# A change to a kernel

A Trainium2 kernel in raw Bass. Each change is traced through the code before it is run; then its result is given, and at the end why.

## The inputs

From the reference program:

~~~python
kernel_name = 'mk_recurrent_d1_jaxref_r8_073b31'
_drawn_inputs = setup_inputs
def setup_inputs(seed: int=0):
    np.random.seed(seed)
    _w = jnp.asarray
    def _L0_attn_setup():
        import jax, jax.numpy as jnp
        import numpy as np
        D_MODEL = 256
        NHEAD = 16
        LN_EPS = 1e-05
        key = jax.random.key(seed)
        ks = jax.random.split(key, 6)
        scale = 1.0 / np.sqrt(D_MODEL)
        return {'x': jax.random.normal(ks[0], (4, 512, D_MODEL), dtype=jnp.float32), 'Wq': jax.random.normal(ks[1], (D_MODEL, D_MODEL), dtype=jnp.float32) * scale, 'Wv': jax.random.normal(ks[2], (D_MODEL, D_MODEL), dtype=jnp.float32) * scale, 'Wg': jax.random.normal(ks[3], (D_MODEL, D_MODEL), dtype=jnp.float32) * scale, 'Wo': jax.random.normal(ks[4], (D_MODEL, D_MODEL), dtype=jnp.float32) * scale, 'beta': jnp.full((NHEAD,), -0.2, dtype=jnp.float32), 'ln_g': jnp.ones((D_MODEL,), dtype=jnp.float32), 'ln_b': jnp.zeros((D_MODEL,), dtype=jnp.float32)}
    _L0_attn_in = _L0_attn_setup()
    def _L0_ffn_setup():
        import jax, jax.numpy as jnp
        import numpy as np
        NUM_EXPERTS = 8
        TOP_K = 2
        key = jax.random.key(seed)
        ks = jax.random.split(key, 5)
        B, L, D, H = (2, 256, 256, 512)
        return {'layer_input': jax.random.normal(ks[0], (B, L, D), jnp.float32), 'router_weight': jax.random.normal(ks[1], (NUM_EXPERTS, D), jnp.float32) * 0.02, 'w_in': jax.random.normal(ks[2], (NUM_EXPERTS, 2 * H, D), jnp.float32) * 0.02, 'w_out': jax.random.normal(ks[3], (NUM_EXPERTS, D, H), jnp.float32) * 0.02, 'bias': jax.random.normal(ks[4], (D,), jnp.float32) * 0.02}
    _L0_ffn_in = _L0_ffn_setup()
    _d = {'L0_attn_x': _L0_attn_in['x'], 'L0_attn_Wq': _L0_attn_in['Wq'], 'L0_attn_Wv': _L0_attn_in['Wv'], 'L0_attn_Wg': _L0_attn_in['Wg'], 'L0_attn_Wo': _L0_attn_in['Wo'], 'L0_attn_beta': _L0_attn_in['beta'], 'L0_attn_ln_g': _L0_attn_in['ln_g'], 'L0_attn_ln_b': _L0_attn_in['ln_b'], 'L0_ffn_router_weight': _L0_ffn_in['router_weight'], 'L0_ffn_w_in': _L0_ffn_in['w_in'], 'L0_ffn_w_out': _L0_ffn_in['w_out'], 'L0_ffn_bias': _L0_ffn_in['bias']}
    _x0 = _d['L0_attn_x']
    _d['L0_attn_x'] = jax.random.normal(jax.random.fold_in(jax.random.key(seed), 1), (8, 512, 256), dtype=_x0.dtype)
    del _x0
    return _d
def setup_inputs(seed=0):
    import zlib
    import numpy as np
    out = dict(_drawn_inputs(seed))
    spreads = {'L0_attn_beta': (-0.20000000298023224, 0.6),
     'L0_attn_ln_g': (1.0, 0.6),
     'L0_attn_ln_b': (0.0, 0.8)}
    factors = {'L0_attn_Wq': 6.976,
     'L0_attn_Wv': 6.883,
     'L0_attn_Wg': 7.312,
     'L0_attn_Wo': 6.877,
     'L0_ffn_router_weight': 8.0,
     'L0_ffn_w_in': 8.0,
     'L0_ffn_w_out': 8.0,
     'L0_ffn_bias': 37.82}
    for name, (base, spread) in spreads.items():
        noise = np.random.default_rng([zlib.crc32(name.encode()), seed]).standard_normal(out[name].shape)
        drawn = base * np.exp(spread * noise) if base else spread * noise
        out[name] = jnp.asarray(drawn.astype(out[name].dtype))
    for name, factor in factors.items():
        out[name] = (out[name] * factor).astype(out[name].dtype)
    return out
~~~

## The kernel

This version passes the check below. Parts that the changes do not touch are left out, as marked.

~~~python
from contextlib import ExitStack
import numpy as np
import concourse.bass as bass
from concourse import mybir
F32, F16, I32 = mybir.dt.float32, mybir.dt.float16, mybir.dt.int32
ALU, ACT, AX = mybir.AluOpType, mybir.ActivationFunctionType, mybir.AxisListType
P = 128
B, S, D = 8, 512, 256
T = B * S
NT = T // P
KD = D // P
TPC = S // P
CH = B
NH = 16
E, HID, TOPK = 8, 512, 2
KH = HID // P
BLOCK = 256
SB = BLOCK // P
PAIRS = TOPK * T // BLOCK
SINGLES = E - 1
BLOCKS = PAIRS + SINGLES
UNIT_ROWS = P
LIST = PAIRS + E
REGION = T + BLOCK
SLOTS = E * REGION + BLOCK
META = 4
ROW = D + META
EW = KD * 2 * HID + KH * D
W_CHUNKS = CH - 2
PIECES = 4
PIECE = E * EW // (W_CHUNKS * PIECES)
STAGES = 4
X_EARLY = 7
AHEAD = 4
GROUPS = 2
GT = NT // GROUPS
GC = CH // GROUPS
WSCALE = 16.0
EPS = 1e-5
MASKED = -3.0e38
ROWS_OUT = T + P
N_SCATTERS = TOPK * NT
SCATTERS_FIRST = 14
SCATTERS_IN = (9, 9, 8, 8, 8, 8, 0, 0)
POOL_ADDS = (1, 3, 5)
def repeat(eng, peeled, end, stride, body):
    for i in range(0, peeled, stride):
        body(i)
    with eng.Fori(peeled, end - stride + 1, stride) as i:
        body(i)
def units(b):
    return SB if not isinstance(b, int) or b < PAIRS else 1
def units_before(b, i):
    if not isinstance(b, int):
        return b if i == 0 else b - 1
    return sum(units(a) for a in range(i, b, 2))
def units_upto(b, i):
    if not isinstance(b, int):
        return b + 2 if i == 0 else b + 1
    return sum(units(a) for a in range(i, b + 1, 2))
def scatters_other(b, i):
    if not isinstance(b, int):
        return b if i == 0 else b + 1
    return sum(units(a) for a in range(1 - i, b, 2))
def build(nc, x, wq, wv, wg, wo, beta, ln_g, ln_b, router, w_exp, bias, out):
    ctx = ExitStack()
    with ctx:
        def sb(name, shape, dt=F32):
            return ctx.enter_context(nc.sbuf_tensor(name, shape, dt))
        def sem(name):
            return ctx.enter_context(nc.semaphore(name))
        slots_dram = nc.dram_tensor("slots_dram", (SLOTS, ROW), F32).ap()
        y_dram = nc.dram_tensor("y_dram", (ROWS_OUT, D), F32).ap()
# ... lines 74 to 77 left out
        rows_raw = sb("rows_raw", [P, NT * ROW])
# ... lines 79 to 82 left out
        WORK = 5 * KD * S + STAGES * PIECE
# ... lines 84 to 114 left out
        ys = [part(rows_raw, SB * D).rearrange("p (s d) -> p s d", d=D) for _ in range(2)]
        is_first, gate_c, dest_f = [[part(rows_raw, SB) for _ in range(2)] for _ in range(3)]
        dest = [part(rows_raw, SB).bitcast(I32) for _ in range(2)]
        one_in = part(rows_raw, SINGLES * META).rearrange("p (n r) -> p n r", r=META)
        one_first, one_gate = [part(rows_raw, SINGLES) for _ in range(2)]
        one_dest = part(rows_raw, SINGLES).bitcast(I32)
# ... lines 121 to 123 left out
        res = [part(w_raw, TPC * D).rearrange("p (t d) -> p t d", t=TPC) for _ in range(CH)]
# ... lines 125 to 169 left out
        blk_e = sb("blk_e", [P, BLOCKS])
        blk_off = sb("blk_off", [1, BLOCKS], I32)
        blk_row = sb("blk_row", [1, BLOCKS], I32)
        pos_i = [sb(f"pos_i{c}", [P, NT], I32) for c in range(TOPK)]
        bankA, bankB, bankC, bankD = [
            ctx.enter_context(nc.psum_tensor(f"bank{n}", [P, 2, 512], F32)) for n in "ABCD"]
        AB = [bankA, bankB]
# ... lines 177 to 179 left out
        def silu_ps(c):
            return (bankA, bankB, bankC, bankD)[c % 4]
        def gt_ps(i):
            return AB[i][:, 0, :].rearrange("p (m n) -> p m n", m=KH)
        def flat(a):
            return a.rearrange("p m n -> p (m n)")
        x_loaded = [sem(f"x_loaded{i}") for i in range(2)]
# ... lines 187 to 189 left out
        consts, pool_step = sem("consts"), sem("pool_step")
# ... lines 191 to 207 left out
        x_early_loaded, x_late_loaded = sem("x_early_loaded"), sem("x_late_loaded")
        slot_loaded = [sem(f"slot_loaded{i}") for i in range(2)]
        meta_loaded, xt_loaded = [[sem(f"{n}{i}") for i in range(2)] for n in ("meta_loaded", "xt_loaded")]
        slot_hi_ready, slot_lo_ready, h_ps, y_ps, y_sb = map(
            sem, ("slot_hi_ready", "slot_lo_ready", "h_ps", "y_ps", "y_sb"))
        sil_ready, g_ready, g_hi_ready, g_split = map(
            sem, ("sil_ready", "g_ready", "g_hi_ready", "g_split"))
        one_h_ps, one_sil, one_g, one_gt_ps, one_g_hi, one_split = map(
            sem, ("one_h_ps", "one_sil", "one_g", "one_gt_ps", "one_g_hi", "one_split"))
        meta_ready, one_meta_loaded, one_meta_ready, dest_ready = map(
            sem, ("meta_ready", "one_meta_loaded", "one_meta_ready", "dest_ready"))
        y_scattered = [sem(f"y_scattered{i}") for i in range(2)]
        y_loaded = [sem(f"y_loaded{c}") for c in range(CH)]
        moe_silu, gated, dve_added, pool_added = map(sem, ("moe_silu", "gated", "dve_added", "pool_added"))
# ... lines 222 to 229 left out
        def _(sp):
# ... lines 231 to 259 left out
            sp.wait_ge(pads_filled, 16 * (E + 1))
            sp.wait_ge(rows_scattered, 16 * N_SCATTERS)
            def load_slots(b, i):
                row = sp.value_load(blk_row[0:1, bass.ds(b, 1)], min_val=0, max_val=E * REGION // P)
                sp.dma_start(slot_in[i][:, 0:units(b), :], slots_v[:, bass.ds(row, units(b)), 0:D])\
                  .then_inc(slot_loaded[i], 16)
            def load_meta(b, i):
                if not isinstance(b, int) or b >= 2:
                    sp.wait_ge(meta_ready, b - 1)
                row = sp.value_load(blk_row[0:1, bass.ds(b, 1)], min_val=0, max_val=E * REGION // P)
                sp.dma_start(meta_in[i], slots_v[:, bass.ds(row, SB), D:ROW]).then_inc(meta_loaded[i], 16)
            def transpose_slots(b, i):
                sp.wait_ge(slot_lo_ready, b + 1)
                if isinstance(b, int) and b >= PAIRS + 2:
                    sp.wait_ge(one_h_ps, b - PAIRS - 1)
                elif not isinstance(b, int) or b >= 2:
                    sp.wait_ge(h_ps, b * 2 - 2)
                if not isinstance(b, int) or 2 <= b < BLOCKS - 2:
                    load_slots(b + 2, i)
                for s in range(units(b)):
                    sp.dma_start_transpose(xT[i][:, :, s * P:s * P + P],
                                           split16[i][:, s, :, :].rearrange("p h d -> p (h d)"))\
                      .then_inc(xt_loaded[i], 16)
# ... lines 283 to 289 left out
                load_meta(b, b)
            def next_slots(b, i):
                transpose_slots(b, i)
                if not isinstance(b, int) or 3 <= b < PAIRS + 1:
                    load_meta(b - 1, 1 - i)
            def two(b):
                next_slots(b, 0)
                next_slots(b + 1, 1)
                for c in range(b - 2, min(b, X_EARLY)) if isinstance(b, int) and b >= 2 else ():
                    if c == 0:
                        sp.wait_ge(w_lo_ready, W_CHUNKS * PIECES)
                        sp.wait_ge(o_ps, CH)
                    tiles = slice(c * TPC, (c + 1) * TPC)
                    sp.dma_start(x_early[:, tiles, :].rearrange("p t d -> p (t d)"), x_again[:, c, :])\
                      .then_inc(x_early_loaded, 16)
                for n in range(b - 2, min(b, SINGLES)) if isinstance(b, int) else ():
                    row = sp.value_load(blk_row[0:1, PAIRS + n:PAIRS + n + 1], min_val=0,
                                        max_val=E * REGION // P)
                    sp.dma_start(one_in[:, n:n + 1, :], slots_v[:, bass.ds(row, 1), D:ROW])\
                      .then_inc(one_meta_loaded, 16)
            for b in range(2, X_EARLY + 3, 2):
                two(b)
            with sp.Fori(X_EARLY + 3, PAIRS - 3, 2) as b:
                two(b)
            for b in range(PAIRS - 2, BLOCKS):
                next_slots(b, b % 2)
            sp.wait_ge(y_ps, BLOCKS)
            sp.dma_start(flat(x_late), x_again[:, X_EARLY, :]).then_inc(x_late_loaded, 16)
            for i in range(2):
                sp.wait_ge(y_scattered[i], 16 * units_before(BLOCKS, i))
# ... lines 320 to 330 left out
        def _(pool):
# ... lines 332 to 398 left out
                done = end
            n_meta = n[0]
            def meta(b, i, first):
                pool.wait_ge(meta_loaded[i], b * 8 + 16 if i == 0 else b * 8 + 8)
                if not first:
                    pool.wait_ge(y_sb, b - 1)
                e_b = blk_e[:, bass.ds(b, 1)].to_broadcast([P, SB])
                pool.tensor_tensor(is_first[i][:, :], meta_in[i][:, :, 0], e_b, ALU.subtract)\
                    .then_inc(pool_step, 1)
                pool.wait_ge(pool_step, b * 3 + n_meta + 1)
                pool.tensor_tensor(spare[:, i:i + 1], spare[:, 6:7], spare[:, 6:7], ALU.add)
                pool.tensor_scalar(is_first[i][:, :], is_first[i][:, :], 0.0, None, ALU.is_equal)\
                    .then_inc(pool_step, 1)
                pool.wait_ge(pool_step, b * 3 + n_meta + 2)
                pool.tensor_tensor(gate_c[i][:, :], meta_in[i][:, :, 1], is_first[i][:, :], ALU.mult)\
                    .then_inc(pool_step, 1)
                pool.wait_ge(pool_step, b * 3 + n_meta + 3)
                pool.tensor_tensor(gate_c[i][:, :], gate_c[i][:, :], meta_in[i][:, :, 2], ALU.add)
                pool.tensor_copy(dest_f[i][:, :], meta_in[i][:, :, 3]).then_inc(meta_ready, 1)
            def meta_ones():
                pool.wait_ge(one_meta_loaded, 16 * SINGLES)
                before = n_meta + 3 * PAIRS
                pool.tensor_tensor(one_first, one_in[:, :, 0], blk_e[:, PAIRS:BLOCKS], ALU.subtract)\
                    .then_inc(pool_step, 1)
                pool.wait_ge(pool_step, before + 1)
                pool.tensor_scalar(one_first, one_first, 0.0, None, ALU.is_equal).then_inc(pool_step, 1)
                pool.wait_ge(pool_step, before + 2)
                pool.tensor_tensor(one_gate, one_in[:, :, 1], one_first, ALU.mult).then_inc(pool_step, 1)
                pool.wait_ge(pool_step, before + 3)
                pool.tensor_tensor(one_gate, one_gate, one_in[:, :, 2], ALU.add)
                pool.tensor_copy(one_dest, one_in[:, :, 3]).then_inc(one_meta_ready, 1)
            def scatter_y(b, i, first=False):
                ones = isinstance(b, int) and b >= PAIRS
                pool.wait_ge(y_sb, b + 1)
                if first:
                    pool.wait_ge(y_started, 16 * (NT // (2 * TPC) + 1))
                else:
                    pool.wait_ge(y_scattered[1 - i], 16 * scatters_other(b, i))
                if not ones:
                    pool.wait_ge(meta_ready, b + 1)
                    if not isinstance(b, int) or b >= 2:
                        pool.wait_ge(y_scattered[i], 16 * units_before(b, i))
                    pool.tensor_tensor(spare[:, 2 + i:3 + i], spare[:, 6:7], spare[:, 6:7], ALU.add)
                    pool.tensor_copy(dest[i][:, :], dest_f[i][:, :]).then_inc(dest_ready, 1)
                    pool.wait_ge(dest_ready, b + 1)
                    pool.tensor_tensor(behind_cast[:, i:i + 1], spare[:, 6:7], spare[:, 6:7], ALU.add)
                for s in range(units(b)):
                    to = one_dest[:, b - PAIRS:b - PAIRS + 1] if ones else dest[i][:, s:s + 1]
                    pool.indirect_dma_start(
                        out=y_dram, out_offset=bass.IndirectOffsetOnAxis(to, 0),
                        in_=ys[i][:, s, :], in_offset=None, bounds_check=ROWS_OUT - 1,
                        oob_is_err=True, compute_op=ALU.add).then_inc(y_scattered[i], 16)
            pool.wait_ge(rows_scattered, 16 * N_SCATTERS)
            meta(0, 0, True)
            meta(1, 1, True)
            scatter_y(0, 0, True)
            with pool.Fori(2, PAIRS - 1, 2) as b:
                meta(b, 0, False)
                scatter_y(b - 1, 1)
                meta(b + 1, 1, False)
                scatter_y(b, 0)
            meta_ones()
            scatter_y(PAIRS - 1, 1)
            pool.wait_ge(one_meta_ready, 1)
            for b in range(PAIRS, BLOCKS):
                scatter_y(b, b % 2)
            for c in POOL_ADDS:
                pool.wait_ge(x_early_loaded, 16 * X_EARLY)
                pool.wait_ge(gated, c + 1)
                pool.tensor_tensor(flat(res[c]), flat(res[c]), flat(x_of(c)), ALU.add).then_inc(pool_added, 1)
        @block.scalar
        def _(act):
            act.dma_start(rt_st[:, :, :], router).then_inc(rt_loaded, 16)
# ... lines 472 to 528 left out
            def keep_s(c):
                act.wait_ge(o_ps, c)
                act.activation(s_all[:, bass.ds(c * TPC - TPC, TPC), :].rearrange("p t d -> p (t d)"),
                               bankC[:, :, :].rearrange("p a b -> p (a b)"), ACT.Copy,
                               scale=1.0 / WSCALE).then_inc(s_ready, 1)
            def recur(c, convert=True, last=False):
                later = not isinstance(c, int) or c >= 1
                if last:
                    act.wait_ge(rows_scattered, 16 * N_SCATTERS)
                    high_slots(0, 0)
                    high_slots(1, 1)
                if later:
                    affine(c)
                    split_p(c)
                act.wait_ge(g_ps, c + 1)
                if later:
                    act.wait_ge(p_ready, KD * c)
                act.activation(gate, bankC[:, :, :], ACT.Silu, scale=1.0 / WSCALE).then_inc(gate_ready, 1)
                for i in range(PIECES if convert else 0):
                    convert_w(c, i)
                act.wait_ge(y_rstd, c + 1)
                if later:
                    act.wait_ge(zt_ps, c)
                for j in range(TPC):
                    last = act.activation(z[:, j, :], bankD[:, j // 2, j % 2 * D:j % 2 * D + D],
                                          ACT.Identity, bias=stat[0][:, 2, j:j + 1],
                                          scale=stat[0][:, 1, j:j + 1])
                last.then_inc(z_ready, 1)
                if later:
                    keep_s(c)
            def high_slots(b, i):
                act.wait_ge(slot_loaded[i], b * 8 + 16 if i == 0 else b * 8 + 8)
                if not isinstance(b, int) or b >= 2:
                    act.wait_ge(xt_loaded[i], 16 * units_before(b, i))
                act.activation(split16[i][:, 0:units(b), 0, :], slot_in[i][:, 0:units(b), :], ACT.Copy)\
                   .then_inc(slot_hi_ready, 1)
            def half(b, i, j, before):
                n = units(b) * P
                act.wait_ge(h_ps, b * 2 + j + 1)
                if before >= 1:
                    act.wait_ge(g_ready, b * 2 - 1 + j)
                act.activation(sil[j][:, :, 0:n], AB[j][:, :, 0:n], ACT.Silu,
                               scale=1.0 / WSCALE).then_inc(sil_ready, 1)
                act.wait_ge(g_ready, b * 2 + j + 1)
                if before >= 2:
                    act.wait_ge(y_ps, b - 1)
                act.activation(g_hi[i][:, 2 * j:2 * j + 2, 0:n], g32[j][:, :, 0:n], ACT.Copy)\
                   .then_inc(g_hi_ready, 1)
            def halves(b, i, before):
                half(b, i, 0, before)
                if not isinstance(b, int) or b + 2 < BLOCKS:
                    high_slots(b + 2, i)
                half(b, i, 1, before)
# ... lines 582 to 590 left out
            half(1, 1, 1, 1)
            high_slots(3, 1)
            keep_s(CH)
            with act.Fori(2, PAIRS - 3, 2) as b:
                halves(b, 0, 2)
                halves(b + 1, 1, 2)
            for b in range(PAIRS - 2, PAIRS):
                halves(b, b % 2, 2)
            for n in range(SINGLES):
                b, i = PAIRS + n, (PAIRS + n) % 2
                act.wait_ge(one_h_ps, n + 1)
                if n < 2:
                    act.wait_ge(g_ready, 2 * PAIRS - 1 + n)
                else:
                    act.wait_ge(one_g, n - 1)
                act.activation(flat(sil[i]), AB[i][:, 0, :], ACT.Silu, scale=1.0 / WSCALE).then_inc(one_sil, 1)
                if n < SINGLES - 2:
                    high_slots(b + 2, i)
                act.wait_ge(one_gt_ps, n + 1)
                act.wait_ge(y_ps, b - 1)
                act.activation(g_hi[i][:, :, 0:P], gt_ps(i), ACT.Copy).then_inc(one_g_hi, 1)
            for c in range(CH):
                act.wait_ge(y_loaded[c], 16)
                if c - 4 in POOL_ADDS:
                    act.wait_ge(gated, c - 3)
# ... lines 616 to 619 left out
        def _(dve):
# ... lines 621 to 772 left out
            def recur(c, convert=True, final=False):
                states, _, _, _ = early_buffers
                later = not isinstance(c, int) or c >= 1
                dve.wait_ge(v_ps, c + 1)
                if later:
                    dve.wait_ge(yt_ps, c)
                for m in range(KD):
                    last = dve.tensor_tensor_scan(states[:, m, :], cols[:, 3, m:m + 1].to_broadcast([P, S]),
                                                  bankA[:, m, :], 0.0, ALU.mult, ALU.add)
                last.then_inc(states_ready, 1)
                if not later:
                    count(1)
                    count_blocks()
                for i in range(PIECES if convert else 0):
                    dve.wait_ge(w_hi_ready, (c - 1) * PIECES + (i + 1))
                    piece = bass.ds(((c - 1) * PIECES + i) * PIECE, PIECE)
                    dve.scalar_tensor_tensor(w_lo[:, piece], wst[:, i % STAGES, :], WSCALE, w_hi[:, piece],
                                             ALU.mult, ALU.subtract).then_inc(w_lo_ready, 1)
                dve.wait_ge(q_ps, c + 1)
                dve.wait_ge(states_ready, c + 1)
                dve.scalar_tensor_tensor(states, bankB[:, :, :], 1.0 / WSCALE ** 2, states,
                                         ALU.mult, ALU.mult).then_inc(prod_ready, 1)
                if final:
                    dve.wait_ge(rows_scattered, 16 * N_SCATTERS)
                    low_slots(0, 0)
                    low_slots(1, 1)
                if later:
                    times_gate(c)
                    low_p(c)
                else:
                    place(1)
                dve.wait_ge(yt_ps, c + 1)
                if later:
                    dve.wait_ge(y_var, c)
                else:
                    dve.wait_ge(x_var, CH)
                for j in range(TPC):
                    last = dve.bn_stats(bn[0][:, j, :], bankD[:, j // 2, j % 2 * D:j % 2 * D + D])
                last.then_inc(ybn_done, 1)
                dve.wait_ge(ybn_done, c + 1)
                if later:
                    dve.wait_ge(y_rstd, c)
                dve.memset(spare[:, 4:5], 0.0)
                for j in range(TPC):
                    last = dve.bn_aggr(mv[0][:, j, :], bn[0][:, j, :])
                last.then_inc(yaggr_done, 1)
                dve.wait_ge(yaggr_done, c + 1)
                dve.wait_ge(z_ready, c) if later else dve.wait_ge(x_norm, CH)
                dve.tensor_scalar(stat[0][:, 2, :], mv[0][:, :, 0], -1.0, None, ALU.mult)
                dve.tensor_scalar(stat[0][:, 0, :], mv[0][:, :, 1], EPS, None, ALU.add).then_inc(y_var, 1)
                if isinstance(c, int) and c == 1:
                    list_blocks()
# ... lines 825 to 837 left out
            def low_slots(b, i):
                dve.wait_ge(slot_hi_ready, b + 1)
                dve.tensor_tensor(split16[i][:, 0:units(b), 1, :], slot_in[i][:, 0:units(b), :],
                                  split16[i][:, 0:units(b), 0, :], ALU.subtract).then_inc(slot_lo_ready, 1)
# ... lines 842 to 845 left out
            recur(CH - 1, False, final=True)
            def half(b, i, j):
                n = units(b) * P
                dve.wait_ge(sil_ready, b * 2 + j + 1)
                dve.scalar_tensor_tensor(g32[j][:, :, 0:n], sil[j][:, :, 0:n], 1.0 / WSCALE,
                                         AB[j][:, :, BLOCK:BLOCK + n],
                                         ALU.mult, ALU.mult).then_inc(g_ready, 1)
                dve.wait_ge(g_hi_ready, b * 2 + j + 1)
                dve.tensor_tensor(g_lo[i][:, 2 * j:2 * j + 2, 0:n], g32[j][:, :, 0:n],
                                  g_hi[i][:, 2 * j:2 * j + 2, 0:n], ALU.subtract).then_inc(g_split, 1)
            def gate_y(b, i, first):
                dve.wait_ge(y_ps, b + 1)
                ones = isinstance(b, int) and b >= PAIRS
                if ones:
                    dve.wait_ge(one_meta_ready, 1)
                else:
                    dve.wait_ge(meta_ready, b + 1)
                if not first:
                    dve.wait_ge(y_scattered[i], 16 * units_before(b, i))
                gates = one_gate[:, b - PAIRS:b - PAIRS + 1] if ones else gate_c[i]
                for s in range(units(b)):
                    last = dve.tensor_scalar(ys[i][:, s, :], bankD[:, i, s * D:s * D + D],
                                             gates[:, s:s + 1], None, ALU.mult)
                last.then_inc(y_sb, 1)
            def halves(b, i):
                half(b, i, 0)
                if not isinstance(b, int) or b + 2 < BLOCKS:
                    low_slots(b + 2, i)
                half(b, i, 1)
# ... lines 875 to 880 left out
            half(1, 1, 1)
            low_slots(3, 1)
            gate_y(0, 0, True)
            with dve.Fori(2, PAIRS - 3, 2) as b:
                halves(b, 0)
                gate_y(b - 1, 1, False)
                halves(b + 1, 1)
                gate_y(b, 0, False)
            for b in range(PAIRS - 2, PAIRS):
                halves(b, b % 2)
                gate_y(b - 1, (b - 1) % 2, False)
            for n in range(SINGLES):
                b, i = PAIRS + n, (PAIRS + n) % 2
                dve.wait_ge(one_sil, n + 1)
                if n >= 2:
                    dve.wait_ge(one_gt_ps, n - 1)
                dve.scalar_tensor_tensor(flat(g32[i]), flat(sil[i]), 1.0 / WSCALE, AB[i][:, 1, :],
                                         ALU.mult, ALU.mult).then_inc(one_g, 1)
                if n < SINGLES - 2:
                    low_slots(b + 2, i)
                gate_y(b - 1, 1 - i, False)
                dve.wait_ge(one_g_hi, n + 1)
                dve.tensor_tensor(g_lo[i][:, :, 0:P], gt_ps(i), g_hi[i][:, :, 0:P], ALU.subtract)\
                   .then_inc(one_split, 1)
            gate_y(BLOCKS - 1, (BLOCKS - 1) % 2, False)
            def finish(c):
                dve.wait_ge(moe_silu, c + 1)
                dve.wait_ge(s_ready, CH)
# ... lines 909 to 924 left out
        def _(pe):
            def three(out_ap, pairs, hi_l, lo_l, hi_r, lo_r):
                todo = [(a(k), b(k)) for k in pairs for a, b in ((hi_l, hi_r), (hi_l, lo_r), (lo_l, hi_r))]
                for n, (lhsT, rhs) in enumerate(todo):
                    last = pe.matmul(out_ap, lhsT, rhs, start=(n == 0), stop=(n == len(todo) - 1))
                return last
# ... lines 931 to 996 left out
            def recur(c, last=False):
                states, _, _, _ = early_buffers
                later = not isinstance(c, int) or c >= 1
                if later:
                    pe.wait_ge(prod_ready, c)
                project(bankB, 0, c).then_inc(q_ps, 1)
                if later:
                    transpose_z(c)
                if not isinstance(c, int) or c >= 2:
                    pe.wait_ge(s_ready, c - 1)
                if later:
                    project(bankC, 2, c).then_inc(g_ps, 1)
                pe.wait_ge(prod_ready, c + 1)
                if later:
                    pe.wait_ge(w_ready, KD * c)
                for j in range(TPC):
                    for m in range(KD):
                        y_t = pe.transpose(bankD[:, j // 2, j % 2 * D + m * P:j % 2 * D + m * P + P],
                                            states[:, m, j * P:j * P + P], ident32[:, :])
                y_t.then_inc(yt_ps, 1)
                if not last:
                    pe.wait_ge(states_ready, c + 1)
                    project(bankA, 1, c + 1).then_inc(v_ps, 1)
                if later:
                    pe.wait_ge(gate_ready, c + 1)
                    project_out(c)
            project(bankA, 1, 0).then_inc(v_ps, 1)
            count_ranks(1)
            repeat(pe, 1, CH - 1, 1, recur)
            recur(CH - 1, last=True)
            def weights_at(b):
                return pe.value_load(blk_off[0:1, bass.ds(b, 1)], min_val=0, max_val=(E - 1) * EW)
            def slots_here(b, i):
                pe.wait_ge(xt_loaded[i], 16 * units_upto(b, i))
            def hidden(b, i, j, off, first):
                if not first:
                    pe.wait_ge(g_ready, b * 2 - 1 + j)
                for m in (2 * j, 2 * j + 1):
                    for half in range(2):
                        col = half * HID + m * P
                        last = three(AB[j][:, m % 2, half * BLOCK:half * BLOCK + units(b) * P], range(KD),
                                     lambda k: w_hi[:, bass.ds(off + (k * 2 * HID + col), P)],
                                     lambda k: w_lo[:, bass.ds(off + (k * 2 * HID + col), P)],
                                     lambda k: xT[i][:, k, 0:units(b) * P],
                                     lambda k: xT[i][:, KD + k, 0:units(b) * P])
                last.then_inc(h_ps, 1)
            def outputs(b, i, off, first):
                if isinstance(b, int) and b >= PAIRS:
                    pe.wait_ge(one_split, b - PAIRS + 1)
                else:
                    pe.wait_ge(g_split, b * 2 + 2)
                if first:
                    pe.wait_ge(w_ready, KD * CH)
                else:
                    pe.wait_ge(y_sb, b - 1)
                for s in range(units(b)):
                    last = three(bankD[:, i, s * D:s * D + D], range(KH),
                                 lambda k: g_hi[i][:, k, s * P:s * P + P],
                                 lambda k: g_lo[i][:, k, s * P:s * P + P],
                                 lambda k: w_hi[:, bass.ds(off + (KD * 2 * HID + k * D), D)],
                                 lambda k: w_lo[:, bass.ds(off + (KD * 2 * HID + k * D), D)])
                last.then_inc(y_ps, 1)
            def one_block(b, i):
                off = weights_at(b)
                slots_here(b, i)
                hidden(b, i, 0, off, False)
                hidden(b, i, 1, off, False)
                outputs(b - 1, 1 - i, weights_at(b - 1), False)
# ... lines 1065 to 1075 left out
                outputs(0, 0, weights_at(0), True)
                project_out(CH)
            first_blocks()
            with pe.Fori(2, PAIRS - 3, 2) as b:
                one_block(b, 0)
                one_block(b + 1, 1)
            for b in range(PAIRS - 2, PAIRS):
                one_block(b, b % 2)
            def row_hidden(n, i, off):
                if n < 2:
                    pe.wait_ge(g_ready, 2 * PAIRS - 1 + n)
                else:
                    pe.wait_ge(one_split, n - 1)
                for half in range(2):
                    last = three(AB[i][:, half, :], range(KD),
                                 lambda k: xT[i][:, k, 0:P],
                                 lambda k: xT[i][:, KD + k, 0:P],
                                 lambda k: w_hi[:, bass.ds(off + (k * 2 * HID + half * HID), HID)],
                                 lambda k: w_lo[:, bass.ds(off + (k * 2 * HID + half * HID), HID)])
                last.then_inc(one_h_ps, 1)
            def transpose_g(n, i):
                pe.wait_ge(one_g, n + 1)
                for k in range(KH):
                    last = pe.transpose(gt_ps(i)[:, k, :], flat(g32[i])[:, k * P:k * P + P], ident32[:, :])
                last.then_inc(one_gt_ps, 1)
            off_before, off = weights_at(PAIRS - 1), weights_at(PAIRS)
            for n in range(SINGLES):
                b, i = PAIRS + n, (PAIRS + n) % 2
                slots_here(b, i)
                row_hidden(n, i, off)
                outputs(b - 1, 1 - i, off_before, False)
                off_before = off
                if n < SINGLES - 1:
                    off = weights_at(b + 1)
                transpose_g(n, i)
            outputs(BLOCKS - 1, (BLOCKS - 1) % 2, off_before, False)
_OUT_SHAPE = (B, S, D)
def kernel(L0_attn_x, L0_attn_Wq, L0_attn_Wv, L0_attn_Wg, L0_attn_Wo, L0_attn_beta, L0_attn_ln_g,
           L0_attn_ln_b, L0_ffn_router_weight, L0_ffn_w_in, L0_ffn_w_out, L0_ffn_bias):
# ... lines 1115 to 1135 left out
    args = [nc.dram_tensor(k, v.shape, mybir.dt.from_np(v.dtype), kind="ExternalInput").ap()
            for k, v in arrays.items()]
    out = nc.dram_tensor("out", (T, D), F32, kind="ExternalOutput").ap()
# ... lines 1139 to 1142 left out
~~~

## The check

Each version is built for the chip and then run in the instruction-level simulator with its race detector on. The run must end, and the outputs must be finite and agree with the reference within bounds. A version can fail by a data race, a semaphore race, a deadlock, NaN or inf, wrong values, a read of memory that it has not written, or a refusal by the build. The simulator fills memory that was never written with NaN and refuses most reads of bytes that still belong to an earlier tile. The race detector takes semaphore waits and drains, with what follows from them, as order. Queue order serves between TensorE's matmuls and transposes, except in the row-tile case below; on another engine it does not order a compute instruction's write after an earlier compute instruction's read, whatever the distance. It also counts as data races, when nothing orders them, two engines on one PSUM bank and 32-partition quadrant, reads included; two matmuls from different row tiles of one tiling mode into one bank and quadrant; and two Pool instructions in which different Q7 cores both read or both write the same 16 partitions, the cores being counted from each operand's start partition. A wait on an engine's compute instruction covers its earlier compute instructions. Most reads of SBUF or PSUM bytes last written under another tensor's name are refused, padding included.

## Change 1, to the kernel above

~~~diff
--- before.py
+++ after.py
@@ -19,6 +19,9 @@
 PAIRS = TOPK * T // BLOCK
 SINGLES = E - 1
 BLOCKS = PAIRS + SINGLES
+LATE_PAIRS = 4
+FIRST_ONE = PAIRS - LATE_PAIRS
+PAST_ONES = FIRST_ONE + SINGLES
 UNIT_ROWS = P
 LIST = PAIRS + E
 REGION = T + BLOCK
@@ -48,8 +51,22 @@
         body(i)
     with eng.Fori(peeled, end - stride + 1, stride) as i:
         body(i)
+def is_one(b):
+    return isinstance(b, int) and FIRST_ONE <= b < PAST_ONES
 def units(b):
-    return SB if not isinstance(b, int) or b < PAIRS else 1
+    return 1 if is_one(b) else SB
+def pair_no(b):
+    return b - SINGLES if isinstance(b, int) and b >= PAST_ONES else b
+def listed(b):
+    return PAIRS + b - FIRST_ONE if is_one(b) else pair_no(b)
+def pair_two_back(b):
+    if isinstance(b, int) and b in (PAST_ONES, PAST_ONES + 1):
+        return FIRST_ONE - 1 - (FIRST_ONE - 1 - b) % 2
+    return b - 2
+def metas_upto(b, i):
+    if not isinstance(b, int):
+        return (b * 8 + 16) if i == 0 else (b * 8 + 8)
+    return 16 * sum(not is_one(a) for a in range(i, b + 1, 2))
 def units_before(b, i):
     if not isinstance(b, int):
         return b if i == 0 else b - 1
@@ -180,7 +197,7 @@
         def silu_ps(c):
             return (bankA, bankB, bankC, bankD)[c % 4]
         def gt_ps(i):
-            return AB[i][:, 0, :].rearrange("p (m n) -> p m n", m=KH)
+            return bankC[:, i, :].rearrange("p (m n) -> p m n", m=KH)
         def flat(a):
             return a.rearrange("p m n -> p (m n)")
         x_loaded = [sem(f"x_loaded{i}") for i in range(2)]
@@ -260,20 +277,22 @@
             sp.wait_ge(pads_filled, 16 * (E + 1))
             sp.wait_ge(rows_scattered, 16 * N_SCATTERS)
             def load_slots(b, i):
-                row = sp.value_load(blk_row[0:1, bass.ds(b, 1)], min_val=0, max_val=E * REGION // P)
+                row = sp.value_load(blk_row[0:1, bass.ds(listed(b), 1)], min_val=0, max_val=E * REGION // P)
                 sp.dma_start(slot_in[i][:, 0:units(b), :], slots_v[:, bass.ds(row, units(b)), 0:D])\
                   .then_inc(slot_loaded[i], 16)
             def load_meta(b, i):
                 if not isinstance(b, int) or b >= 2:
-                    sp.wait_ge(meta_ready, b - 1)
-                row = sp.value_load(blk_row[0:1, bass.ds(b, 1)], min_val=0, max_val=E * REGION // P)
+                    sp.wait_ge(meta_ready, pair_no(pair_two_back(b)) + 1)
+                row = sp.value_load(blk_row[0:1, bass.ds(listed(b), 1)], min_val=0, max_val=E * REGION // P)
                 sp.dma_start(meta_in[i], slots_v[:, bass.ds(row, SB), D:ROW]).then_inc(meta_loaded[i], 16)
             def transpose_slots(b, i):
                 sp.wait_ge(slot_lo_ready, b + 1)
-                if isinstance(b, int) and b >= PAIRS + 2:
-                    sp.wait_ge(one_h_ps, b - PAIRS - 1)
-                elif not isinstance(b, int) or b >= 2:
+                if not isinstance(b, int):
                     sp.wait_ge(h_ps, b * 2 - 2)
+                elif is_one(b - 2):
+                    sp.wait_ge(one_h_ps, b - 1 - FIRST_ONE)
+                elif b >= 2:
+                    sp.wait_ge(h_ps, pair_no(b - 2) * 2 + 2)
                 if not isinstance(b, int) or 2 <= b < BLOCKS - 2:
                     load_slots(b + 2, i)
                 for s in range(units(b)):
@@ -290,7 +309,7 @@
                 load_meta(b, b)
             def next_slots(b, i):
                 transpose_slots(b, i)
-                if not isinstance(b, int) or 3 <= b < PAIRS + 1:
+                if not isinstance(b, int) or b >= 3 and not is_one(b - 1):
                     load_meta(b - 1, 1 - i)
             def two(b):
                 next_slots(b, 0)
@@ -309,10 +328,11 @@
                       .then_inc(one_meta_loaded, 16)
             for b in range(2, X_EARLY + 3, 2):
                 two(b)
-            with sp.Fori(X_EARLY + 3, PAIRS - 3, 2) as b:
+            with sp.Fori(X_EARLY + 3, FIRST_ONE - 3, 2) as b:
                 two(b)
-            for b in range(PAIRS - 2, BLOCKS):
+            for b in range(FIRST_ONE - 2, BLOCKS):
                 next_slots(b, b % 2)
+            load_meta(BLOCKS - 1, (BLOCKS - 1) % 2)
             sp.wait_ge(y_ps, BLOCKS)
             sp.dma_start(flat(x_late), x_again[:, X_EARLY, :]).then_inc(x_late_loaded, 16)
             for i in range(2):
@@ -399,25 +419,26 @@
                 done = end
             n_meta = n[0]
             def meta(b, i, first):
-                pool.wait_ge(meta_loaded[i], b * 8 + 16 if i == 0 else b * 8 + 8)
+                pool.wait_ge(meta_loaded[i], metas_upto(b, i))
                 if not first:
-                    pool.wait_ge(y_sb, b - 1)
-                e_b = blk_e[:, bass.ds(b, 1)].to_broadcast([P, SB])
+                    pool.wait_ge(y_sb, pair_two_back(b) + 1)
+                steps = n_meta + (b - SINGLES + 1 if isinstance(b, int) and b >= PAST_ONES else b) * 3
+                e_b = blk_e[:, bass.ds(listed(b), 1)].to_broadcast([P, SB])
                 pool.tensor_tensor(is_first[i][:, :], meta_in[i][:, :, 0], e_b, ALU.subtract)\
                     .then_inc(pool_step, 1)
-                pool.wait_ge(pool_step, b * 3 + n_meta + 1)
+                pool.wait_ge(pool_step, steps + 1)
                 pool.tensor_tensor(spare[:, i:i + 1], spare[:, 6:7], spare[:, 6:7], ALU.add)
                 pool.tensor_scalar(is_first[i][:, :], is_first[i][:, :], 0.0, None, ALU.is_equal)\
                     .then_inc(pool_step, 1)
-                pool.wait_ge(pool_step, b * 3 + n_meta + 2)
+                pool.wait_ge(pool_step, steps + 2)
                 pool.tensor_tensor(gate_c[i][:, :], meta_in[i][:, :, 1], is_first[i][:, :], ALU.mult)\
                     .then_inc(pool_step, 1)
-                pool.wait_ge(pool_step, b * 3 + n_meta + 3)
+                pool.wait_ge(pool_step, steps + 3)
                 pool.tensor_tensor(gate_c[i][:, :], gate_c[i][:, :], meta_in[i][:, :, 2], ALU.add)
                 pool.tensor_copy(dest_f[i][:, :], meta_in[i][:, :, 3]).then_inc(meta_ready, 1)
             def meta_ones():
                 pool.wait_ge(one_meta_loaded, 16 * SINGLES)
-                before = n_meta + 3 * PAIRS
+                before = n_meta + 3 * FIRST_ONE
                 pool.tensor_tensor(one_first, one_in[:, :, 0], blk_e[:, PAIRS:BLOCKS], ALU.subtract)\
                     .then_inc(pool_step, 1)
                 pool.wait_ge(pool_step, before + 1)
@@ -428,44 +449,43 @@
                 pool.tensor_tensor(one_gate, one_gate, one_in[:, :, 2], ALU.add)
                 pool.tensor_copy(one_dest, one_in[:, :, 3]).then_inc(one_meta_ready, 1)
             def scatter_y(b, i, first=False):
-                ones = isinstance(b, int) and b >= PAIRS
+                ones = is_one(b)
                 pool.wait_ge(y_sb, b + 1)
                 if first:
                     pool.wait_ge(y_started, 16 * (NT // (2 * TPC) + 1))
                 else:
                     pool.wait_ge(y_scattered[1 - i], 16 * scatters_other(b, i))
                 if not ones:
-                    pool.wait_ge(meta_ready, b + 1)
+                    pool.wait_ge(meta_ready, pair_no(b) + 1)
                     if not isinstance(b, int) or b >= 2:
                         pool.wait_ge(y_scattered[i], 16 * units_before(b, i))
                     pool.tensor_tensor(spare[:, 2 + i:3 + i], spare[:, 6:7], spare[:, 6:7], ALU.add)
                     pool.tensor_copy(dest[i][:, :], dest_f[i][:, :]).then_inc(dest_ready, 1)
-                    pool.wait_ge(dest_ready, b + 1)
+                    pool.wait_ge(dest_ready, pair_no(b) + 1)
                     pool.tensor_tensor(behind_cast[:, i:i + 1], spare[:, 6:7], spare[:, 6:7], ALU.add)
                 for s in range(units(b)):
-                    to = one_dest[:, b - PAIRS:b - PAIRS + 1] if ones else dest[i][:, s:s + 1]
+                    to = one_dest[:, b - FIRST_ONE:b - FIRST_ONE + 1] if ones else dest[i][:, s:s + 1]
                     pool.indirect_dma_start(
                         out=y_dram, out_offset=bass.IndirectOffsetOnAxis(to, 0),
-                        in_=ys[i][:, s, :], in_offset=None, bounds_check=ROWS_OUT - 1,
+                        in_=ys[i][:, (b - FIRST_ONE) // 2 % 2 if ones else s, :], in_offset=None,
+                        bounds_check=ROWS_OUT - 1,
                         oob_is_err=True, compute_op=ALU.add).then_inc(y_scattered[i], 16)
             pool.wait_ge(rows_scattered, 16 * N_SCATTERS)
             meta(0, 0, True)
             meta(1, 1, True)
             scatter_y(0, 0, True)
-            with pool.Fori(2, PAIRS - 1, 2) as b:
+            with pool.Fori(2, FIRST_ONE - 1, 2) as b:
                 meta(b, 0, False)
                 scatter_y(b - 1, 1)
                 meta(b + 1, 1, False)
                 scatter_y(b, 0)
             meta_ones()
-            scatter_y(PAIRS - 1, 1)
+            scatter_y(FIRST_ONE - 1, 1)
             pool.wait_ge(one_meta_ready, 1)
-            for b in range(PAIRS, BLOCKS):
+            for b in range(FIRST_ONE, BLOCKS):
                 scatter_y(b, b % 2)
-            for c in POOL_ADDS:
-                pool.wait_ge(x_early_loaded, 16 * X_EARLY)
-                pool.wait_ge(gated, c + 1)
-                pool.tensor_tensor(flat(res[c]), flat(res[c]), flat(x_of(c)), ALU.add).then_inc(pool_added, 1)
+                if PAST_ONES <= b + 3 < BLOCKS:
+                    meta(b + 3, (b + 3) % 2, False)
         @block.scalar
         def _(act):
             act.dma_start(rt_st[:, :, :], router).then_inc(rt_loaded, 16)
@@ -564,12 +584,15 @@
                    .then_inc(slot_hi_ready, 1)
             def half(b, i, j, before):
                 n = units(b) * P
-                act.wait_ge(h_ps, b * 2 + j + 1)
-                if before >= 1:
-                    act.wait_ge(g_ready, b * 2 - 1 + j)
+                q = pair_no(b) * 2 + j
+                act.wait_ge(h_ps, q + 1)
+                if isinstance(b, int) and b == PAST_ONES:
+                    act.wait_ge(one_g, SINGLES)
+                elif before >= 1:
+                    act.wait_ge(g_ready, q - 1)
                 act.activation(sil[j][:, :, 0:n], AB[j][:, :, 0:n], ACT.Silu,
                                scale=1.0 / WSCALE).then_inc(sil_ready, 1)
-                act.wait_ge(g_ready, b * 2 + j + 1)
+                act.wait_ge(g_ready, q + 1)
                 if before >= 2:
                     act.wait_ge(y_ps, b - 1)
                 act.activation(g_hi[i][:, 2 * j:2 * j + 2, 0:n], g32[j][:, :, 0:n], ACT.Copy)\
@@ -591,24 +614,25 @@
             half(1, 1, 1, 1)
             high_slots(3, 1)
             keep_s(CH)
-            with act.Fori(2, PAIRS - 3, 2) as b:
+            with act.Fori(2, FIRST_ONE - 3, 2) as b:
                 halves(b, 0, 2)
                 halves(b + 1, 1, 2)
-            for b in range(PAIRS - 2, PAIRS):
+            for b in range(FIRST_ONE - 2, FIRST_ONE):
                 halves(b, b % 2, 2)
             for n in range(SINGLES):
-                b, i = PAIRS + n, (PAIRS + n) % 2
+                b, i = FIRST_ONE + n, (FIRST_ONE + n) % 2
                 act.wait_ge(one_h_ps, n + 1)
                 if n < 2:
-                    act.wait_ge(g_ready, 2 * PAIRS - 1 + n)
+                    act.wait_ge(g_ready, 2 * FIRST_ONE - 1 + n)
                 else:
                     act.wait_ge(one_g, n - 1)
                 act.activation(flat(sil[i]), AB[i][:, 0, :], ACT.Silu, scale=1.0 / WSCALE).then_inc(one_sil, 1)
-                if n < SINGLES - 2:
-                    high_slots(b + 2, i)
+                high_slots(b + 2, i)
                 act.wait_ge(one_gt_ps, n + 1)
                 act.wait_ge(y_ps, b - 1)
                 act.activation(g_hi[i][:, :, 0:P], gt_ps(i), ACT.Copy).then_inc(one_g_hi, 1)
+            for b in range(PAST_ONES, BLOCKS):
+                halves(b, b % 2, 2)
             for c in range(CH):
                 act.wait_ge(y_loaded[c], 16)
                 if c - 4 in POOL_ADDS:
@@ -846,26 +870,30 @@
             recur(CH - 1, False, final=True)
             def half(b, i, j):
                 n = units(b) * P
-                dve.wait_ge(sil_ready, b * 2 + j + 1)
+                q = pair_no(b) * 2 + j
+                dve.wait_ge(sil_ready, q + 1)
+                if isinstance(b, int) and b == PAST_ONES:
+                    dve.wait_ge(one_gt_ps, SINGLES)
                 dve.scalar_tensor_tensor(g32[j][:, :, 0:n], sil[j][:, :, 0:n], 1.0 / WSCALE,
                                          AB[j][:, :, BLOCK:BLOCK + n],
                                          ALU.mult, ALU.mult).then_inc(g_ready, 1)
-                dve.wait_ge(g_hi_ready, b * 2 + j + 1)
+                dve.wait_ge(g_hi_ready, q + 1)
                 dve.tensor_tensor(g_lo[i][:, 2 * j:2 * j + 2, 0:n], g32[j][:, :, 0:n],
                                   g_hi[i][:, 2 * j:2 * j + 2, 0:n], ALU.subtract).then_inc(g_split, 1)
             def gate_y(b, i, first):
                 dve.wait_ge(y_ps, b + 1)
-                ones = isinstance(b, int) and b >= PAIRS
+                ones = is_one(b)
+                n = b - FIRST_ONE if ones else 0
                 if ones:
                     dve.wait_ge(one_meta_ready, 1)
                 else:
-                    dve.wait_ge(meta_ready, b + 1)
+                    dve.wait_ge(meta_ready, pair_no(b) + 1)
                 if not first:
-                    dve.wait_ge(y_scattered[i], 16 * units_before(b, i))
-                gates = one_gate[:, b - PAIRS:b - PAIRS + 1] if ones else gate_c[i]
+                    dve.wait_ge(y_scattered[i], 16 * units_before(b - 2 if n >= 2 else b, i))
+                gates = one_gate[:, n:n + 1] if ones else gate_c[i]
                 for s in range(units(b)):
-                    last = dve.tensor_scalar(ys[i][:, s, :], bankD[:, i, s * D:s * D + D],
-                                             gates[:, s:s + 1], None, ALU.mult)
+                    last = dve.tensor_scalar(ys[i][:, n // 2 % 2 if ones else s, :],
+                                             bankD[:, i, s * D:s * D + D], gates[:, s:s + 1], None, ALU.mult)
                 last.then_inc(y_sb, 1)
             def halves(b, i):
                 half(b, i, 0)
@@ -881,27 +909,29 @@
             half(1, 1, 1)
             low_slots(3, 1)
             gate_y(0, 0, True)
-            with dve.Fori(2, PAIRS - 3, 2) as b:
+            with dve.Fori(2, FIRST_ONE - 3, 2) as b:
                 halves(b, 0)
                 gate_y(b - 1, 1, False)
                 halves(b + 1, 1)
                 gate_y(b, 0, False)
-            for b in range(PAIRS - 2, PAIRS):
+            for b in range(FIRST_ONE - 2, FIRST_ONE):
                 halves(b, b % 2)
                 gate_y(b - 1, (b - 1) % 2, False)
             for n in range(SINGLES):
-                b, i = PAIRS + n, (PAIRS + n) % 2
+                b, i = FIRST_ONE + n, (FIRST_ONE + n) % 2
                 dve.wait_ge(one_sil, n + 1)
                 if n >= 2:
                     dve.wait_ge(one_gt_ps, n - 1)
                 dve.scalar_tensor_tensor(flat(g32[i]), flat(sil[i]), 1.0 / WSCALE, AB[i][:, 1, :],
                                          ALU.mult, ALU.mult).then_inc(one_g, 1)
-                if n < SINGLES - 2:
-                    low_slots(b + 2, i)
+                low_slots(b + 2, i)
                 gate_y(b - 1, 1 - i, False)
                 dve.wait_ge(one_g_hi, n + 1)
                 dve.tensor_tensor(g_lo[i][:, :, 0:P], gt_ps(i), g_hi[i][:, :, 0:P], ALU.subtract)\
                    .then_inc(one_split, 1)
+            for b in range(PAST_ONES, BLOCKS):
+                halves(b, b % 2)
+                gate_y(b - 1, (b - 1) % 2, False)
             gate_y(BLOCKS - 1, (BLOCKS - 1) % 2, False)
             def finish(c):
                 dve.wait_ge(moe_silu, c + 1)
@@ -1025,12 +1055,14 @@
             repeat(pe, 1, CH - 1, 1, recur)
             recur(CH - 1, last=True)
             def weights_at(b):
-                return pe.value_load(blk_off[0:1, bass.ds(b, 1)], min_val=0, max_val=(E - 1) * EW)
+                return pe.value_load(blk_off[0:1, bass.ds(listed(b), 1)], min_val=0, max_val=(E - 1) * EW)
             def slots_here(b, i):
                 pe.wait_ge(xt_loaded[i], 16 * units_upto(b, i))
             def hidden(b, i, j, off, first):
-                if not first:
-                    pe.wait_ge(g_ready, b * 2 - 1 + j)
+                if isinstance(b, int) and b == PAST_ONES:
+                    pe.wait_ge(one_g, SINGLES - (FIRST_ONE + SINGLES - 1 - j) % 2)
+                elif not first:
+                    pe.wait_ge(g_ready, pair_no(b) * 2 - 1 + j)
                 for m in (2 * j, 2 * j + 1):
                     for half in range(2):
                         col = half * HID + m * P
@@ -1041,10 +1073,10 @@
                                      lambda k: xT[i][:, KD + k, 0:units(b) * P])
                 last.then_inc(h_ps, 1)
             def outputs(b, i, off, first):
-                if isinstance(b, int) and b >= PAIRS:
-                    pe.wait_ge(one_split, b - PAIRS + 1)
+                if is_one(b):
+                    pe.wait_ge(one_split, b - FIRST_ONE + 1)
                 else:
-                    pe.wait_ge(g_split, b * 2 + 2)
+                    pe.wait_ge(g_split, pair_no(b) * 2 + 2)
                 if first:
                     pe.wait_ge(w_ready, KD * CH)
                 else:
@@ -1076,16 +1108,16 @@
                 outputs(0, 0, weights_at(0), True)
                 project_out(CH)
             first_blocks()
-            with pe.Fori(2, PAIRS - 3, 2) as b:
+            with pe.Fori(2, FIRST_ONE - 3, 2) as b:
                 one_block(b, 0)
                 one_block(b + 1, 1)
-            for b in range(PAIRS - 2, PAIRS):
+            for b in range(FIRST_ONE - 2, FIRST_ONE):
                 one_block(b, b % 2)
             def row_hidden(n, i, off):
                 if n < 2:
-                    pe.wait_ge(g_ready, 2 * PAIRS - 1 + n)
+                    pe.wait_ge(g_ready, 2 * FIRST_ONE - 1 + n)
                 else:
-                    pe.wait_ge(one_split, n - 1)
+                    pe.wait_ge(one_g, n - 1)
                 for half in range(2):
                     last = three(AB[i][:, half, :], range(KD),
                                  lambda k: xT[i][:, k, 0:P],
@@ -1095,12 +1127,14 @@
                 last.then_inc(one_h_ps, 1)
             def transpose_g(n, i):
                 pe.wait_ge(one_g, n + 1)
+                if n >= 2:
+                    pe.wait_ge(one_split, n - 1)
                 for k in range(KH):
                     last = pe.transpose(gt_ps(i)[:, k, :], flat(g32[i])[:, k * P:k * P + P], ident32[:, :])
                 last.then_inc(one_gt_ps, 1)
-            off_before, off = weights_at(PAIRS - 1), weights_at(PAIRS)
+            off_before, off = weights_at(FIRST_ONE - 1), weights_at(FIRST_ONE)
             for n in range(SINGLES):
-                b, i = PAIRS + n, (PAIRS + n) % 2
+                b, i = FIRST_ONE + n, (FIRST_ONE + n) % 2
                 slots_here(b, i)
                 row_hidden(n, i, off)
                 outputs(b - 1, 1 - i, off_before, False)
@@ -1108,7 +1142,9 @@
                 if n < SINGLES - 1:
                     off = weights_at(b + 1)
                 transpose_g(n, i)
-            outputs(BLOCKS - 1, (BLOCKS - 1) % 2, off_before, False)
+            for b in range(PAST_ONES, BLOCKS):
+                one_block(b, b % 2)
+            outputs(BLOCKS - 1, (BLOCKS - 1) % 2, weights_at(BLOCKS - 1), False)
 _OUT_SHAPE = (B, S, D)
 def kernel(L0_attn_x, L0_attn_Wq, L0_attn_Wv, L0_attn_Wg, L0_attn_Wo, L0_attn_beta, L0_attn_ln_g,
            L0_attn_ln_b, L0_ffn_router_weight, L0_ffn_w_in, L0_ffn_w_out, L0_ffn_bias):
~~~

### Trace

**Step 1. The hunks, in order.**
- Constants: PAIRS = 2·4096/256 = 32, SINGLES = 7, BLOCKS = 39. New: FIRST_ONE = 28, PAST_ONES = 35.
- Helpers: `is_one`, `units`, `pair_no`, `listed`, `pair_two_back`, `metas_upto`.
- `gt_ps` moves from bankA/bankB to bankC, one bank per parity.
- SP: row indices, `meta_ready`, `h_ps` and `one_h_ps` counts, the loop end, and a last `load_meta(38)`.
- Pool: counts in `meta`, `meta_ones` and `scatter_y`; `ys` half chosen by `(b - FIRST_ONE) // 2 % 2` for singles; loop end; `meta(b+3)` inserted; the `for c in POOL_ADDS` loop deleted.
- Act, DVE, PE: singles run as blocks 28–34, then pairs 35–38; counts for `g_ready`, `one_g`, `one_gt_ps`, `one_split`, `g_split`.

**Step 2. Order and list indices.** Positions 0–27 are pairs. Positions 28–34 are singles with `listed` 32–38. Positions 35–38 are pairs with `listed` 28–31. All 39 list entries are visited once. `blk_e[:, PAIRS:BLOCKS]` in `meta_ones` still names the singles, and the `one_in` loads use `PAIRS + n`. The indices are consistent.

**Step 3. SP loops.** The static loop takes b = 2, 4, 6, 8. The Fori starts at 10 with end 25, so its last trip is b = 24, covering 24 and 25. The tail takes 26–38. Metas are loaded for b−1 unless it is a single: 25, 26, 27, then 35 at b = 36, 36 at 37, 37 at 38, and 38 from the added line. `metas_upto(35, 1)` counts 14 odd pairs plus 35, giving 240. Fourteen odd metas were loaded before it, so the count meets exactly this load.

**Step 4. Are `meta_in`, `gate_c` and `dest_f` reused too early?** `pair_two_back(35)` = 27 − (−8)%2 = 27, and for 36 it is 27 − 1 = 26. `load_meta(35)` waits for `meta_ready` 28, so meta(27) has read its input. meta(35) waits for `y_sb` 28, which covers gate_y(27). For 37 the wait is `y_sb` 36 and for 38 it is 37. The `dest_f` reader of two pairs back is behind Pool's own `dest_ready` wait. This suspicion closes.

**Step 5. Pool step counts.** Before meta(35): 28·3 pair steps plus 3 from `meta_ones` give 87. The code gives (35 − 7 + 1)·3 = 87. At 38 it gives 96, after 3·3 more. Agreement holds.

**Step 6. Can the early metas deadlock?** meta(35) runs after scatter_y(32). It needs SP's next_slots(36), hence `slot_lo_ready` 37 and `one_h_ps` 36 − 1 − 28 = 7. DVE issues low_slots(36) at n = 6, before gate_y(33). The gate_y(32) before it waits `units_before(30, 0)`, that is scatters up to block 28, which are already issued. PE's row_hidden(6) needs `one_g` 5. Nothing there needs scatter_y(33).
meta(36), after scatter_y(33), needs low_slots(37) in halves(35) and `h_ps` 58 from hidden(35). meta(37), after scatter_y(34), needs `y_sb` 36; gate_y(35) waits for scatters up to 33 and `meta_ready` 29, both available. meta(38) needs gate_y(36), with `meta_ready` 30. There is no cycle in this stretch.

**Step 7. `ys` halves.** The half is n // 2 % 2: blocks 28, 30, 32, 34 use 0, 1, 0, 1 of ys[0], and 29, 31, 33 use 0, 1, 0 of ys[1]. gate_y(30) writes half 1 after all even pairs before 28 are scattered. gate_y(32) rewrites half 0 after the wait covering block 28. gate_y(35) waits for everything through 33. The scatter reads the same half as the gate wrote. Closed.

**Step 8. PSUM and g buffers.** transpose_g(n) writes bankC[i]; its earlier readers at n−2 are Act's g_hi copy and DVE's subtract, and `one_split ≥ n−1` covers the subtract, which itself waited for `one_g_hi`. row_hidden(n) rewrites AB[i] after `one_g ≥ n−1`; that DVE instruction had waited for Act's silu read of the same blocks. For n < 2, bankC's last Act reader is keep_s(8), earlier in Act's stream than the silu whose `one_sil` DVE waits for before it raises the `one_g` that PE waits on.
At block 35, hidden j = 0 writes bankA, last used by n = 6: wait 7 − 34%2 = 7. For j = 1, bankB, last used by n = 5: wait 7 − 33%2 = 6. DVE's `one_gt_ps` 7 protects g32 from the transposes. Act's `one_g` 7 protects `sil`. At 36, q = 58 and the wait is 57, which covers q = 56, the last reader of sil[0]. These close.

**Step 9. Slots at the boundaries.** high_slots(35) waits for `xt_loaded` of 33, so split16[1] is free. `slot_loaded` counts one load per block of either size, and b·8 + 8 or + 16 matches. load_slots(38) is issued at b = 36, since 36 < 37. `slots_here` uses `units_upto`, which sums the new unit sizes. No mismatch appears.

**Step 10. The deleted Pool loop.** The old stream ended with
`pool.tensor_tensor(flat(res[c]), flat(res[c]), flat(x_of(c)), ALU.add).then_inc(pool_added, 1)` for c in (1, 3, 5).
The question is whether anything replaces it. In the loop's place the hunk adds only `meta(b + 3, ...)` and its `if`. No added line in any engine increments `pool_added` or adds x for chunks 1, 3 and 5. `POOL_ADDS` stays defined and Act still has `if c - 4 in POOL_ADDS`, so the division of the residual adds is unchanged. `finish`'s body and SP's tail (lines 320–330) are left out, but they are untouched by the diff.

**Step 11. What waited on it?** `pool_added` is declared beside `dve_added`. In the passing version, the output of chunks 1, 3 and 5 is stored from `res[c]` after Pool's add. Here a store by another engine's DMA, reading bytes Pool writes, needs a semaphore, and the Trainium skill's page "DMA: Bandwidth & Descriptors" places semaphore waits on the issuing sequencer before dispatch. No printed line waits on `pool_added`, so the wait must lie in an unchanged omitted line; otherwise the passing version would have raced on `res[c]`. With the increment gone, the semaphore stays at 0 and a wait for 1 never ends. The exact line is not visible. Were there no such wait, chunks 1, 3 and 5 would lack x and be wrong.

**Step 12. Weighing.** The renumbering, the bank move and the early metas hold in every count tried. The certain defect is the lost producer of `pool_added`. It blocks the output stores on every schedule, ahead of any comparison of values. Forecast: the engine that stores the outputs is expected to stand at its `pool_added` wait for ever, a hang; wrong values come second.

Verdict before the run: it deadlocks (chance of passing: 4 in 100).

### Result

The version failed with a data race.

~~~text
RaceCondition: Single-core race (core 0)
READ(rows_raw) without proper synchronization with prior op WRITE(rows_raw) which is Pool instruction #476, but this READ is only synchronized with Pool instructions through #474.
Prior Instruction I-1769 :  PL TensorCopy out=[dt.float32@rows_raw_set+8218:[[8320, 128], [1, 2]]] in=[dt.float32@rows_raw_set+2059:[[8320, 128], [4, 2]]]  update:S[meta_ready]++1
Current Instruction I-1775 :  PL TensorCopy out=[dt.int32@rows_raw_set+8222:[[8320, 128], [1, 2]]] in=[dt.float32@rows_raw_set+8218:[[8320, 128], [1, 2]]]  update:S[dest_ready]++1
~~~

## Trying a fix

The message sets the `dest_f` write (`meta_ready`, #476, I-1769) against the read in `scatter_y` (I-1775), with Pool synchronized only through #474, the gate multiply covered by `pool_step`. `meta(b + 3, ...)` brings this about: after scatter_y(34), meta(37) refills `dest_f[1]`; scatter_y(35) then reads it, but `meta_ready` 29 covers only meta(35). Likewise meta(38) precedes scatter_y(36). Waiting for more would scatter block 35 to block 37's rows; step 4 missed this order. Each scatter must copy its destinations before the meta two blocks later. Using `b + 2` at both places supplies that without another buffer. The change also deleted the `POOL_ADDS` additions, found in step 10; a left-out wait likely needs `pool_added`, so the loop returns.

~~~diff
--- before.py
+++ after.py
@@ -485,6 +485,10 @@
             for b in range(FIRST_ONE, BLOCKS):
                 scatter_y(b, b % 2)
-                if PAST_ONES <= b + 3 < BLOCKS:
-                    meta(b + 3, (b + 3) % 2, False)
+                if PAST_ONES <= b + 2 < BLOCKS:
+                    meta(b + 2, b % 2, False)
+            for c in POOL_ADDS:
+                pool.wait_ge(x_early_loaded, 16 * X_EARLY)
+                pool.wait_ge(gated, c + 1)
+                pool.tensor_tensor(flat(res[c]), flat(res[c]), flat(x_of(c)), ALU.add).then_inc(pool_added, 1)
         @block.scalar
         def _(act):
~~~

The late metas now follow scatters 33, 34, 35 and 36, so scatter_y(35) and scatter_y(36) read their own destinations, and `dest_ready` 29 and 30 order those reads before meta(37) and meta(38). Their `pool_step` counts do not move. gate_y(37) needs meta(37), which needs only `y_sb` 36, so no cycle appears. The restored loop supplies `pool_added`. The left-out storage overlaps and tail waits remain a risk, but a pass is more likely. Chance of passing: 77 in 100.

The patched version passed the check.

The pass confirms the new order and the restored loop together; neither was tested alone, and the patched version was not run on a chip. It cures the fault, giving up one scatter of lead for each late meta. That a left-out wait needs `pool_added` stays a guess. The forecast's "needs only `y_sb` 36" is false: meta(37) also waits for `meta_loaded[1]` at 256 and for its own `pool_step` counts.

## Why change 1 failed

The rule comes from the check and the code: a read needs a wait or an explicit drain that covers the write it takes its data from, and a refill of a buffer must be ordered behind the last reader of the data it replaces. Before the change `scatter_y(b - 1, 1)` stood before `meta(b + 1, 1, False)`, and its `dest_ready` wait covered the read of `dest_f[1]`.

A chip is harmed: by the code's order, block 35's rows would be added at block 37's destinations (not run).

The trace in hindsight. Step 4 went wrong: "The `dest_f` reader of two pairs back is behind Pool's own `dest_ready` wait." It assumed scatter_y(35) had been issued before meta(37). Step 6 itself places meta(37) "after scatter_y(34)", and asked only about deadlock. `gate_c` was safe, through `y_sb` 36. Step 12's claim that the early metas hold is false for the same reason.

Steps 10 and 11 found a second change in the work done, the lost `POOL_ADDS` loop, which the patched version restores. Step 12 ranked it as the first fault, yet that loop stood at Pool's end, after every scatter, so the `dest_f` conflict comes earlier. Whether the lost loop would hang or give wrong values was not run.

To carry over. When preparation for a later block is moved ahead in a double-buffered pipeline, write out the issue order at the boundary and check each buffer it writes against that buffer's own last reader. A wait that frees one buffer (`gate_c`) does not free its neighbour (`dest_f`).
